# A change to a kernel

A Trainium2 kernel in raw Bass. Each change is traced through the code before it is run; then its result is given, and at the end why.

## The inputs

From the reference program:

~~~python
kernel_name = 'mk_gps_d1_gnn_r8_305a37'
~~~

The reference program's inputs, by name, type and shape:

~~~text
x: float32 [12500, 256]
src: int32 [200000]
dst: int32 [200000]
L0_gnn_weight: float32 [256, 256]
L0_gnn_attn_l: float32 [4, 64]
L0_gnn_attn_r: float32 [4, 64]
L0_mix_Wq: float32 [256, 256]
L0_mix_Wk: float32 [256, 256]
L0_mix_Wv: float32 [256, 256]
L0_mix_Wm: float32 [256, 256]
L0_mix_W1: float32 [512, 512]
L0_mix_W2: float32 [512, 256]
L0_mix_g1: float32 [256]
L0_mix_b1: float32 [256]
L0_mix_g2: float32 [256]
L0_mix_b2: float32 [256]
L0_ffn_sW1: float32 [256, 256]
L0_ffn_sb1: float32 [256]
L0_ffn_sW2: float32 [256, 128]
L0_ffn_sb2: float32 [128]
L0_ffn_sW3: float32 [128, 256]
L0_ffn_sb3: float32 [256]
L0_ffn_eW1: float32 [4, 256, 128]
L0_ffn_eb1: float32 [4, 128]
L0_ffn_eW2: float32 [4, 128, 64]
L0_ffn_eb2: float32 [4, 64]
L0_ffn_eW3: float32 [4, 64, 256]
L0_ffn_eb3: float32 [4, 256]
L0_ffn_gW: float32 [256, 4]
L0_ffn_gb: float32 [4]
~~~

## The kernel

This version passes the check below. Parts that the changes do not touch are left out, as marked.

~~~python
from contextlib import ExitStack
import concourse.bass as bass
from concourse import mybir
F32 = mybir.dt.float32
F32R = mybir.dt.float32r
I32 = mybir.dt.int32
ALU = mybir.AluOpType
ACT = mybir.ActivationFunctionType
AXX = mybir.AxisListType.X
N_NODES = 12500
C = 256
HEADS, HEAD_CH = 4, 64
MIX_HEADS, MIX_CH = 8, 32
EXPERTS, TOPK = 4, 2
LN_EPS, ATT_EPS = 1e-5, 1e-6
P = 128
R = 125
T = 4
GR = R * T
NG = N_NODES // GR
CK = C // P
BANK = 512
XT_W = C + HEADS
XA_W = XT_W + HEADS
KX_W = C + 2
QUAD = 32
SPRAY = 112
W_AT, W_TOTAL = {}, 0
for _name, _chunks, _cols in (("Wq", 2, 256), ("W1", 4, 512), ("W2", 4, 256), ("sW1", 2, 256), ("sW2", 2, 128),
                              ("sW3", 1, 256), ("eW1", 8, 128), ("eW2", 4, 128), ("eW3", 2, 256)):
    W_AT[_name] = (W_TOTAL, _cols)
    W_TOTAL += _chunks * _cols
SEMAPHORES = (
    "base", "den", "den_rows", "dx", "e1_lo", "e1_mm", "e1_relu", "e2_hi", "e2_lo", "e2_mm", "e2_relu", "e2g",
    "g_hi", "g_split", "gate_rows", "gates", "gath0", "gath1", "gb", "gnn", "gw", "h_lo", "h_mm", "h_relu", "hb_mm", "ident", "lg", "lg_mm", "lt_mm",
    "idx0", "idx1", "k_exp", "k_hi", "k_mm", "k_split", "kf", "kvT", "kv_mm", "kx", "kxT", "kxs", "kxt_mm", "mT",
    "mT_hi", "m_mm", "m_norm", "masks", "mt", "mv_m", "mv_x1", "mv_y", "mv_z", "out", "out_mm", "p1_act",
    "p1_dve", "p1_pe", "p1_pool", "q", "q_den", "q_exp", "q_min", "q_mm", "qz", "qz_hi", "rs_m", "rs_x1", "rs_y",
    "rs_z", "s1_lo", "s1_mm", "s1_relu", "s2_lo", "s2_mm", "s2_relu", "scaleT", "scale_t", "soft_exp", "soft_sub",
    "st0", "st1", "t", "tab0", "tab1", "tables", "top_exp", "w2", "w2_mean", "w_first", "w_hi", "w_later", "w_lo",
    "w_split1", "xT_free", "xl0", "xl1", "xo0", "xo1", "x0", "x1", "x1T", "x1T_hi", "x1t", "x_split", "xmid", "xn1", "xr_hi",
    "xr_ones", "xt_mm", "xts", "y", "y0", "y1", "zT", "zf", "z_hi", "z_norm", "zeroed", "zt",
)
FIRST_LOADS, LATER_LOADS = 4, 30
def gps_layer(nc, A):
    ctx = ExitStack()
    with ctx:
        def sb(name, shape, dt=F32, stack=ctx):
            return stack.enter_context(nc.sbuf_tensor(name, shape, dt))
        S = {name: ctx.enter_context(nc.semaphore("s_" + name)) for name in SEMAPHORES}
        def due(count):
            return not isinstance(count, int) or count > 0
        table_xt = nc.dram_tensor("table_xt", [N_NODES, XT_W], F32)
        table_al = nc.dram_tensor("table_al", [N_NODES, HEADS], F32)
        xt_rows = table_xt.ap().rearrange("(g p j) n -> g p (j n)", p=R, j=T)
        al_rows = table_al.ap().rearrange("(g p j) n -> g p (j n)", p=R, j=T)
        xT_hi_rows = nc.dram_tensor("xT_hi_table", [NG, P, CK * GR], F32).ap()
        xT_lo_rows = nc.dram_tensor("xT_lo_table", [NG, P, CK * GR], F32).ap()
        rn_rows = nc.dram_tensor("rn_table", [NG, R, 2 * T], F32).ap()
        x_rows = A["x"].rearrange("(g p j) n -> g p (j n)", p=R, j=T)
        out_rows = A["out"].rearrange("(g p j) n -> g p (j n)", p=R, j=T)
        def flat(t):
            return t[:].rearrange("p j n -> p (j n)")
        src_rows = A["src"][0:N_NODES].rearrange("(g p j) -> g p j", p=R, j=T)
        dst_rows = A["dst"][0:N_NODES].rearrange("(g p j) -> g p j", p=R, j=T)
        ident = sb("ident", [P, P])
        w_hi = sb("w_hi", [P, W_TOTAL], F32R)
        w_lo = sb("w_lo", [P, W_TOTAL], F32R)
        out_bias = sb("out_bias", [P, C], F32R)
# ... lines 70 to 74 left out
        b2_bc = sb("b2_bc", [R, C])
        h_bias = sb("h_bias", [P, 4])
        s1_bias = sb("s1_bias", [P, 2])
        e1_bias = sb("e1_bias", [P, EXPERTS])
        s2_bias = sb("s2_bias", [P, 1])
        e2_bias = sb("e2_bias", [P, 2])
        beats = sb("beats", [R, EXPERTS, 2, EXPERTS])
        neg_half = sb("neg_half", [R, T])
        eps = sb("eps", [R, T])
        scale_rows = sb("scale_rows", [R, T, P])
        rn1 = [sb(f"rn1_{n}", [R, 2, T]) for n in range(2)]
        rn2 = [sb(f"rn2_{n}", [R, 2, T]) for n in range(2)]
        xb = [sb(f"xb{n}", [R, T, C]) for n in range(2)]
        bn = [sb(f"bn_{n}", [R, T, 6]) for n in "xmyz"]
        mv = [sb(f"mv_{n}", [R, T, 2]) for n in "xmyzv"]
        rs = [sb(f"rs_{n}", [R, T]) for n in "xmyzv"]
        nm = [sb(f"nm_{n}", [R, T]) for n in "xmyzv"]
        veps = [sb(f"veps_{n}", [R, T]) for n in "xmyzv"]
        nmean = [sb(f"nmean_{n}", [R, T]) for n in "xmyzv"]
        LX, LM, LY, LZ = (0, 4), 1, 2, 3
# ... lines 95 to 107 left out
        ctx1 = ExitStack()
# ... lines 109 to 111 left out
        wx_hi = sb("wx_hi", [P, CK, XA_W], F32R, stack=ctx1)
        wx_lo = sb("wx_lo", [P, CK, XA_W], F32R, stack=ctx1)
        x1T_hi = [sb(f"x1T_hi{n}", [P, CK, GR], F32R, stack=ctx1) for n in range(2)]
        x1T_lo = [sb(f"x1T_lo{n}", [P, CK, GR], F32R, stack=ctx1) for n in range(2)]
        wv = sb("wv", [P, CK, C], stack=ctx1)
        wm = sb("wm", [P, CK, C], stack=ctx1)
        g1_col = sb("g1_col", [P, CK], stack=ctx1)
        b1_col = sb("b1_col", [P, CK], stack=ctx1)
        ob_raw = sb("ob_raw", [P, C], stack=ctx1)
        ob_hi = sb("ob_hi", [P, C], F32R, stack=ctx1)
        w2_nmean = sb("w2_nmean", [P, 4], stack=ctx1)
        head_mask = sb("head_mask", [P, P], stack=ctx1)
        gw_raw = sb("gw_raw", [P, CK, EXPERTS], stack=ctx1)
        xn1 = [sb(f"xn1_{n}", [R, T, C], stack=ctx1) for n in range(2)]
        xr_hi = [sb(f"xr_hi{n}", [R, T, KX_W], F32R, stack=ctx1) for n in range(2)]
        xr_lo = [sb(f"xr_lo{n}", [R, T, KX_W], F32R, stack=ctx1) for n in range(2)]
        kf = [sb(f"kf{n}", [R, T, C], stack=ctx1) for n in range(2)]
        k_hi = [sb(f"k_hi{n}", [R, T, C], F32R, stack=ctx1) for n in range(2)]
        k_lo = [sb(f"k_lo{n}", [R, T, C], F32R, stack=ctx1) for n in range(2)]
        xts = [sb(f"xts{n}", [R, T, XT_W], stack=ctx1) for n in range(2)]
        als = [sb(f"als{n}", [R, T, HEADS], stack=ctx1) for n in range(2)]
        kx = sb("kx", [P, CK, KX_W], stack=ctx1)
        kxT = w_raw[:, 0:CK * C].rearrange("p (c n) -> p c n", c=CK)
        kvT = sb("kvT", [P, CK, P], stack=ctx1)
# ... lines 136 to 139 left out
        scaleT = sb("scaleT", [P, GR], F32R)
# ... lines 141 to 169 left out
        top_e = sb("top_e", [R, T, EXPERTS])
        top_s = sb("top_s", [R, T])
        top_hi = sb("top_hi", [R, T, EXPERTS], F32R)
# ... lines 173 to 175 left out
        psum = ctx.enter_context(nc.psum_tensor("psum", [P, 8, BANK], F32))
        def colT(b, n=None):
            return psum[:, b, 0:GR] if n is None else psum[:, b:b + n, 0:GR]
        def rowt(b, j):
            return psum[0:R, b + j // 2, (j % 2) * C:(j % 2 + 1) * C]
        def rows4(b):
            return psum[0:R, b:b + 2, :].rearrange("p b (j n) -> p (b j) n", j=2)
        def wslice(t, name, chunk, lo=0, n=None):
            at, cols = W_AT[name]
            at += chunk * cols + lo
            return t[:, at:at + (cols if n is None else n)]
        def split_mm(pe, out, w, x, first, last):
            (wh, wl), (xh, xl) = w, x
            pe.matmul(out, wh, xh, start=first, stop=False)
            pe.matmul(out, wh, xl, start=False, stop=False)
            return pe.matmul(out, wl, xh, start=False, stop=last)
        block = ctx.enter_context(nc.Block())
        def steps(eng, step, first, last):
            turns = (last - first) // 2
            with eng.Fori(first, first + 2 * turns, 2) as i:
                step(i, first % 2)
                step(i + 1, (first + 1) % 2)
            for i in range(first + 2 * turns, last):
                step(i, i % 2)
        def dma16(v, par):
            return 16 * (v // 2 + 1) if isinstance(v, int) else 8 * (v - par) + 16
        def sixteenths(dma, out, in_, sem):
            dma.dma_start(out[0:SPRAY], in_[0:SPRAY]).then_inc(S[sem], 16)
            dma.dma_start(out[SPRAY:R], in_[SPRAY:R]).then_inc(S[sem], 16)
        def load_idx(sp, v, par):
            sp.dma_start(idx[par][:, 0, :], src_rows[v]).then_inc(S[f"idx{par}"], 16)
            sp.dma_start(idx[par][:, 1, :], dst_rows[v]).then_inc(S[f"idx{par}"], 16)
        def wr(name, chunks):
            at, cols = W_AT[name]
            return w_raw[:, at:at + chunks * cols].rearrange("p (c n) -> p c n", c=chunks)
        def rows_of(name):
            return A[name].rearrange("(c p) n -> p c n", p=P)
        def column(name):
            return A[name].rearrange("(c p) -> p c", p=P)
# ... lines 215 to 219 left out
        def enter_phase2(eng):
            eng.wait_ge(S["p1_pe"], 1)
            eng.wait_ge(S["p1_act"], 1)
            eng.wait_ge(S["p1_dve"], 1)
            eng.wait_ge(S["p1_pool"], 1)
            eng.wait_ge(S["tables"], 1)
        @block.sync
        def _(sp):
            def load_x(v, par, prefix):
                sixteenths(sp, flat(xb[par]), x_rows[v], f"{prefix}{par}")
            def store_xT(v, par):
                sp.wait_ge(S["x1T"], v + 1)
                sp.dma_start(xT_hi_rows[v], flat(x1T_hi[par]).bitcast(F32)).then_inc(S[f"xo{par}"], 16)
                sp.dma_start(xT_lo_rows[v], flat(x1T_lo[par]).bitcast(F32)).then_inc(S[f"xo{par}"], 16)
                sixteenths(sp, rn_rows[v], flat(rn1[par]), f"xo{par}")
            def load_xT(v, par):
                sp.dma_start(flat(xT_hi[par]).bitcast(F32), xT_hi_rows[v]).then_inc(S[f"xl{par}"], 16)
                sp.dma_start(flat(xT_lo[par]).bitcast(F32), xT_lo_rows[v]).then_inc(S[f"xl{par}"], 16)
            def load_rn(v, par):
                sixteenths(sp, flat(rn2[par]), rn_rows[v], f"y{par}")
# ... lines 240 to 249 left out
            def load(to, of):
                sp.dma_start(to, of, allow_slow_non_contiguous=True).then_inc(S["w_later"], 16)
            def load_weights(v):
# ... lines 253 to 281 left out
                    load(e2_bias[:], A["L0_ffn_eb2"].rearrange("e g -> (e g)").rearrange("(q p) -> p q", p=P))
                elif v == 13:
                    load(g2_bc[:], A["L0_mix_g2"].partition_broadcast(R))
                    load(b2_bc[:], A["L0_mix_b2"].partition_broadcast(R))
                elif v == 14:
                    sp.wait_ge(S["zeroed"], 1)
                    for e in range(EXPERTS):
                        load(ew2_halves[:, e, e % 2, :], A["L0_ffn_eW2"][e])
                elif v in (15, 16, 17):
                    at = 32 * (v - 15)
                    load(ob_raw[at:at + EXPERTS, :], A["L0_ffn_eb3"])
                    load(ob_raw[at + EXPERTS:at + EXPERTS + 1, :], A["L0_ffn_sb3"].rearrange("(o n) -> o n", o=1))
            def phase1(v, par):
                if not isinstance(v, int) or v + 3 < NG:
                    sp.wait_ge(S["xn1"], T * (v + 2))
                    load_x(v + 3, 1 - par, "x")
                elif v + 2 <= NG:
                    sp.wait_ge(S["xn1"], T * (v + 2))
                    load_x((v + 3) % 2, (v + 3) % 2, "y")
                    load_idx(sp, (v + 3) % 2, (v + 3) % 2)
                if isinstance(v, int) and v == NG - 3:
                    sp.wait_ge(S["xo0"], 4 * dma16(NG - 3, 0))
                    load_xT(0, 0)
                    load_rn(0, 0)
                if isinstance(v, int) and v == NG - 2:
                    sp.wait_ge(S["xo1"], 4 * dma16(NG - 2, 1))
                    load_rn(1, 1)
                if not isinstance(v, int) or v + 1 < NG:
                    store_xT(v + 1, 1 - par)
                sp.wait_ge(S["xts"], 2 * (v + 1))
                sixteenths(sp, xt_rows[v], flat(xts[par]), f"tab{par}")
                sixteenths(sp, al_rows[v], flat(als[par]), f"tab{par}")
# ... lines 314 to 324 left out
            def phase2(i, par, a=True, c=True, more=True, next_xT=True):
                if next_xT:
                    sp.wait_ge(S["xT_free"], i)
                    load_xT(i + 1, 1 - par)
                if a and more:
                    sp.wait_ge(S[f"gath{par}"], 8 * dma16(i, par))
                    load_idx(sp, i + 2, par)
                if c:
                    if due(i - 1):
                        sp.wait_ge(S["out"], i - 1)
                    sixteenths(sp, out_rows[i - 2], flat(xmid[par]), f"st{par}")
                if a and more:
                    sp.wait_ge(S["t"], i + 1)
                    load_x(i + 2, par, "y")
                    load_rn(i + 2, par)
# ... lines 340 to 347 left out
        def _(pe):
            def transposes(src, b, done, norm=None, before=0):
                for j in range(T):
                    if norm is not None:
                        pe.wait_ge(S[norm], before + j + 1)
                    for c in range(CK):
                        last = pe.transpose(psum[:, b + c, j * R:(j + 1) * R], src[:, j, c * P:(c + 1) * P],
                                            ident[0:R, 0:R])
                last.then_inc(S[done], 1)
            def tile(t, c, j):
                return t[:, c, j * R:(j + 1) * R]
            def p1_transpose(v, par):
                if due(v):
                    pe.wait_ge(S["x1T"], v)
                transposes(xn1[par], 0, "x1t", "xn1", T * v)
            def p1_k(v, par):
                pe.wait_ge(S["x1T"], v + 1)
                if due(v):
                    pe.wait_ge(S["kf"], v)
                for j in range(T):
                    for c in range(CK):
                        last = split_mm(pe, rowt(2, j), (tile(x1T_hi[par], c, j), tile(x1T_lo[par], c, j)),
                                        (wk_hi[:, c, :], wk_lo[:, c, :]), c == 0, c == CK - 1)
                last.then_inc(S["k_mm"], 1)
            def p1_table(v, par, pair):
                if due(2 * v + pair):
                    pe.wait_ge(S["xts"], 2 * v + pair)
                for j in (2 * pair, 2 * pair + 1):
                    for c in range(CK):
                        last = split_mm(pe, psum[0:R, 4 + j % 2, 0:XA_W],
                                        (tile(x1T_hi[par], c, j), tile(x1T_lo[par], c, j)),
                                        (wx_hi[:, c, :], wx_lo[:, c, :]), c == 0, c == CK - 1)
                last.then_inc(S["xt_mm"], 1)
            def p1_kx(v, par, pair, first=False, last=False):
                if pair == 0:
                    pe.wait_ge(S["k_split"], v + 1)
                    pe.wait_ge(S["x_split"], v + 1)
                for j in (2 * pair, 2 * pair + 1):
                    for q in range(CK):
                        end = split_mm(pe, psum[:, 6 + q, 0:KX_W],
                                       (k_hi[par][:, j, q * P:(q + 1) * P], k_lo[par][:, j, q * P:(q + 1) * P]),
                                       (xr_hi[par][:, j, :], xr_lo[par][:, j, :]),
                                       first and j == 0, last and j == T - 1)
                if pair == 1:
                    end.then_inc(S["kx"], 1)
            def phase1(v, par, kx=True, more=True):
                p1_k(v, par)
                if more:
                    p1_transpose(v + 1, 1 - par)
                for pair in range(2):
                    p1_table(v, par, pair)
                    if kx:
                        p1_kx(v - 1, 1 - par, pair, first=isinstance(v, int) and v == 1)
            def hidden(name, chunk, o, b, x, n=CK):
                for c in range(n):
                    last = split_mm(pe, colT(b), (wslice(w_hi, name, chunk + c, o * P, P),
                                                  wslice(w_lo, name, chunk + c, o * P, P)),
                                    (x[0][:, c, :], x[1][:, c, :]), c == 0, c == n - 1)
                return last
            def p2_q(i, par):
                pe.wait_ge(S[f"xl{par}"], 2 * dma16(i, par))
                for q in range(CK):
                    last = hidden("Wq", 0, q, 6 + q, (xT_hi[par], xT_lo[par]))
                last.then_inc(S["q_mm"], 1)
            def p2_den(i):
                pe.wait_ge(S["q"], i + 1)
                for q in range(CK):
                    for j in range(T):
                        last = pe.matmul(psum[j * QUAD:(j + 1) * QUAD, 6, 0:R], kden[:, q, :], tile(qf, q, j),
                                         start=q == 0, stop=q == CK - 1)
                last.then_inc(S["den"], 1)
            pe.wait_ge(S["ident"], 1)
            p1_transpose(0, 0)
            pe.wait_ge(S["w_split1"], 1)
# ... lines 422 to 451 left out
            def w1_part(half, o, b, x):
                for c in range(CK):
                    k = 2 * half + c
                    last = split_mm(pe, colT(b), (wslice(w_hi, "W1", k, o * P, P), wslice(w_lo, "W1", k, o * P, P)),
                                    (x[0][:, c, :], x[1][:, c, :]), k == 0, k == 3)
                return last
# ... lines 458 to 468 left out
                        last = split_mm(pe, rowt(0, j), (tile(h_hi, k, j), tile(h_lo, k, j)),
                                        (wslice(w_hi, "W2", k), wslice(w_lo, "W2", k)), k == 0, k == 3)
                last.then_inc(S["w2"], 1)
            def phase2(i, par, a=True, b=True, c=True, started=False):
                xT, mT, zT = (xT_hi[par], xT_lo[par]), (mT_hi, mT_lo), (z_hi, z_lo)
                xT_old = (xT_hi[1 - par], xT_lo[1 - par])
                def transpose_scales():
                    if due(i - 1):
                        pe.wait_ge(S["gate_rows"], i - 1)
                    for j in range(T):
                        last = pe.transpose(psum[:, 5, j * R:(j + 1) * R], scale_rows[:, j, :], ident[0:R, 0:R])
                    last.then_inc(S["scale_t"], 1)
                def logits_of_z():
                    pe.wait_ge(S["zf"], i - 1)
                    for c in range(CK):
                        for j in range(T):
                            last = pe.matmul(psum[j * QUAD:(j + 1) * QUAD, 1, 0:R], gate_w[:, c, :], tile(zf, c, j),
                                             start=c == 0, stop=c == CK - 1)
                    return last
                def hidden_of_xn():
                    w1_part(0, 0, 4, xT)
                    w1_part(0, 1, 5, xT)
# ... lines 491 to 525 left out
                if c:
# ... lines 527 to 529 left out
                    for e in range(EXPERTS):
                        if e == 2:
                            pe.wait_ge(S["s1_relu"], 2 * (i - 2) + 1)
                            pe.transpose(psum[0:R, 5, 0:P], logitsT[:], ident[:]).then_inc(S["lt_mm"], 1)
                        hidden("eW1", 2 * e, 0, 1 + e, zT).then_inc(S["e1_mm"], 1)
                if b and not c:
# ... lines 536 to 543 left out
                if a:
                    pe.wait_ge(S["den_rows"], i + 1)
                    for q in range(CK):
                        pe.matmul(colT(6 + q), den_sel[:, q, :], rdenT[:], start=True, stop=True).then_inc(S["dx"], 1)
                if c:
                    if due(i - 1):
# ... lines 550 to 561 left out
                    if due(i - 1):
                        pe.wait_ge(S["scaleT"], i - 1)
                    if due(i - 1):
                        pe.wait_ge(S["s2_relu"], i - 1)
# ... lines 566 to 611 left out
        def _(act):
            def normalize(out, src, which, done):
                for j in range(T):
                    act.activation(out[:, j, :], src(j), ACT.Identity, bias=nm[which][:, j:j + 1],
                                   scale=rs[which][:, j:j + 1]).then_inc(S[done], 1)
            def p1_norm(v, par):
                act.wait_ge(S["rs_x1"], v + 1)
                if due(v - 1):
                    act.wait_ge(S["x1t"], v - 1)
                if due(v - 1):
                    act.wait_ge(S["x_split"], v - 1)
                normalize(xn1[par], lambda j: xb[par][:, j, :], LX[par], "xn1")
            def p1_copyT(v, par):
                act.wait_ge(S["x1t"], v + 1)
                if due(2 * (v - 1)):
                    act.wait_ge(S["xt_mm"], 2 * (v - 1))
                if due(4 * dma16(v - 2, par)):
                    act.wait_ge(S[f"xo{par}"], 4 * dma16(v - 2, par))
                act.activation(x1T_hi[par][:], colT(0, 2), ACT.Copy).then_inc(S["x1T_hi"], 1)
            def phase1(v, par, more=2):
                act.wait_ge(S["k_mm"], v + 1)
                if due(v - 1):
                    act.wait_ge(S["k_split"], v - 1)
                act.activation(kf[par][:], rows4(2), ACT.Exp).then_inc(S["k_exp"], 1)
                if more >= 1:
                    p1_copyT(v + 1, 1 - par)
                for pair in range(2):
                    act.wait_ge(S["xt_mm"], 2 * v + pair + 1)
                    if pair == 0:
                        if due(4 * dma16(v - 2, par)):
                            act.wait_ge(S[f"tab{par}"], 4 * dma16(v - 2, par))
                    act.activation(als[par][:, 2 * pair:2 * pair + 2, :], psum[0:R, 4:6, XT_W:XA_W], ACT.Copy)
                    act.activation(xts[par][:, 2 * pair:2 * pair + 2, :], psum[0:R, 4:6, 0:XT_W],
                                   ACT.Copy).then_inc(S["xts"], 1)
                if more >= 2:
                    p1_norm(v + 2, par)
# ... lines 648 to 654 left out
            for v in range(NG - 3, NG):
# ... lines 656 to 665 left out
                lo, hi = plain_parts[v - (NG - 3)]
                act.activation(w_hi[:, lo:hi], w_raw[:, lo:hi], ACT.Copy).then_inc(S["w_hi"], 1)
            def p2_exp(i):
                act.wait_ge(S["q_min"], i + 1)
                act.activation(qf[:], qf[:], ACT.Exp).then_inc(S["q_exp"], 1)
            act.wait_ge(S["kxt_mm"], 1)
            act.activation(kxT[:], psum[:, 4:6, 0:C], ACT.Copy).then_inc(S["kxT"], 1)
            p2_exp(0)
            act.wait_ge(S["p1_pe"], 1)
            act.activation(g_hi[:], psum[:, 5, :].rearrange("p (q n) -> p q n", q=CK),
                           ACT.Copy).then_inc(S["g_hi"], 1)
            act.drain().then_inc(S["p1_act"], 1)
            def relu_split(out, hi, b, bias, count, mm, done):
                if due(count):
                    act.wait_ge(S[mm], count)
                act.activation(out, colT(b), ACT.Relu, bias=bias)
                act.activation(hi, colT(b), ACT.Relu, bias=bias).then_inc(S[done], 1)
            def copy_scales(i):
                if due(i - 1):
                    act.wait_ge(S["scale_t"], i - 1)
                act.activation(scaleT[:], colT(5), ACT.Copy).then_inc(S["scaleT"], 1)
            def soft_exp(i, a, c):
                act.wait_ge(S["soft_sub"], i + 1)
                part = slice(0 if c else 1, 2 if a else 1)
                act.activation(soft_e[:, part, :, :], soft[:, part, :, :], ACT.Exp).then_inc(S["soft_exp"], 1)
            def phase2(i, par, a=True, b=True, c=True, started=False):
                if b:
                    if due(i):
                        act.wait_ge(S["mt"], i)
                    act.activation(mT_hi[:], colT(0, 2), ACT.Copy).then_inc(S["mT_hi"], 1)
                if c:
                    if due(i - 1):
# ... lines 698 to 704 left out
                for o in range(2):
# ... lines 706 to 708 left out
                    if c and o == 0:
                        if due(i - 1):
                            act.wait_ge(S["zt"], i - 1)
                        act.activation(z_hi[:], colT(0, 2), ACT.Copy).then_inc(S["z_hi"], 1)
                if c:
                    act.wait_ge(S["zT"], i - 1)
                    act.activation(zf[:], colT(0, 2), ACT.Copy).then_inc(S["zf"], 1)
                if b:
                    if due(2 * (i - 2)):
# ... lines 718 to 721 left out
                if c:
                    if due(i - 2):
                        act.wait_ge(S["s2_lo"], i - 2)
                    for o in range(2):
                        relu_split(relu[2][:, o, :], s1_hi[:, o, :], 5 if o == 0 else 0, s1_bias[:, o:o + 1],
                                   2 * (i - 2) + o + 1, "s1_mm", "s1_relu")
                        if o == 0:
                            act.wait_ge(S["lg_mm"], i - 1)
                            act.activation(logitsT[:], psum[:, 1, 0:R], ACT.Copy).then_inc(S["lg"], 1)
                if a and not started:
                    p2_exp(i)
                if c:
# ... lines 734 to 748 left out
                    if due(i - 1):
                        act.wait_ge(S["gates"], i - 1)
                    act.activation(top_e[:], soft_e[:, 0, :, :], ACT.Exp).then_inc(S["top_exp"], 1)
                if c:
                    copy_scales(i)
                if a:
                    for q in range(CK):
                        act.wait_ge(S["q_den"], 2 * i + q + 1)
                        act.activation(z_hi[:, q, :], qf[:, q, :], ACT.Copy).then_inc(S["qz_hi"], 1)
                if c:
                    if due(i - 1):
# ... lines 760 to 768 left out
                    for q in range(2):
                        if due(2 * (i - 2) + q + 1):
                            act.wait_ge(S["e2g"], 2 * (i - 2) + q + 1)
                        act.activation(h_hi[:, q, :], relu[0][:, q, :], ACT.Copy).then_inc(S["e2_hi"], 1)
                if a:
                    act.wait_ge(S["rs_m"], i + 1)
# ... lines 775 to 785 left out
        def _(dve):
            tt, ts, stt = dve.tensor_tensor, dve.tensor_scalar, dve.scalar_tensor_tensor
            def stats(which, tiles, src):
                for j in tiles:
                    dve.bn_stats(bn[which % 4][:, j, :], src(j))
            def aggregate(which, done):
                dve.drain()
                for j in range(T):
                    last = dve.bn_aggr(mv[which][:, j, :], bn[which % 4][:, j, :])
                last.then_inc(S[done], 1)
            def p1_stats(v, par):
                dve.drain()
                if due(2 * dma16(v, par)):
                    dve.wait_ge(S[f"x{par}"], 2 * dma16(v, par))
                if due(v - 1):
                    dve.wait_ge(S["rs_x1"], v - 1)
                stats(LX[par], range(T), lambda j: xb[par][:, j, :])
                aggregate(LX[par], "mv_x1")
# ... lines 804 to 816 left out
            dve.drain()
            tt(wx_lo[:], wx_raw[:], wx_hi[:], ALU.subtract).then_inc(S["w_split1"], 1)
            def p1_lowT(v, par):
                dve.wait_ge(S["x1T_hi"], v + 1)
                tt(x1T_lo[par][:], colT(0, 2), x1T_hi[par][:], ALU.subtract).then_inc(S["x1T"], 1)
            def phase1(v, par, more=2):
                if due(v - 1):
                    dve.wait_ge(S["kx"], v - 1)
                dve.wait_ge(S["xn1"], T * (v + 1))
                if isinstance(v, int) and v < 2:
                    dve.wait_ge(S["xr_ones"], 1)
                dve.tensor_copy(xr_hi[par][:, :, 0:C], xn1[par][:]).then_inc(S["xr_hi"], 1)
                if more >= 2:
                    p1_stats(v + 2, par)
                dve.wait_ge(S["k_exp"], v + 1)
                ts(kf[par][:], kf[par][:], 1.0, None, ALU.min)
                dve.drain()
                stt(kf[par][:], rows4(2), 1.0, kf[par][:], ALU.add, ALU.max).then_inc(S["kf"], 1)
                if more >= 1:
                    p1_lowT(v + 1, 1 - par)
                dve.drain()
                dve.tensor_copy(k_hi[par][:], kf[par][:]).then_inc(S["k_hi"], 1)
# ... lines 839 to 842 left out
            steps(dve, phase1, 2, NG - 3)
            w2 = w_raw[:, W_AT["W2"][0]:W_AT["W2"][0] + 4 * C].rearrange("p (k n) -> p k n", k=4)
            def small_constants():
                dve.memset(head_mask[:], 0.0)
                dve.drain()
                for h in range(P // MIX_CH):
                    dve.memset(head_mask[h * MIX_CH:(h + 1) * MIX_CH, h * MIX_CH:(h + 1) * MIX_CH], 1.0)
                dve.wait_ge(S["w_later"], 16 * LATER_LOADS)
                for e in range(EXPERTS):
                    tt(gate_sel[:, e // 2, e % 2 * HEAD_CH:(e % 2 + 1) * HEAD_CH],
                       ident[:, e:e + 1].broadcast_to([P, HEAD_CH]),
                       ident[:, 32 + e:33 + e].broadcast_to([P, HEAD_CH]), ALU.add)
                dve.wait_ge(S["zeroed"], 1)
                dve.tensor_copy(gate_w[:, :, 0:EXPERTS], gw_raw[:])
                for at in (0, 32):
                    dve.tensor_copy(out_bias[at:at + EXPERTS + 1, :], ob_raw[at:at + EXPERTS + 1, :])
                dve.tensor_copy(ob_hi[64:64 + EXPERTS + 1, :], ob_raw[64:64 + EXPERTS + 1, :])
                dve.reduce_sum(w2_nmean[:], w2, AXX)
                dve.drain()
                ts(w2_nmean[:], w2_nmean[:], -1.0 / C, None, ALU.mult).then_inc(S["w2_mean"], 1)
                tt(out_bias[64:64 + EXPERTS + 1, :], ob_raw[64:64 + EXPERTS + 1, :], ob_hi[64:64 + EXPERTS + 1, :],
                   ALU.subtract)
            def second_parts(n):
                dve.wait_ge(S["w_hi"], n + 1)
                lo, hi = plain_parts[n]
                tt(w_lo[:, lo:hi], w_raw[:, lo:hi], w_hi[:, lo:hi], ALU.subtract).then_inc(S["w_lo"], 1)
                if n == 1:
                    for k in range(4):
                        stt(wslice(w_lo, "W2", k), wslice(w_raw, "W2", k), w2_nmean[:, k:k + 1],
                            wslice(w_hi, "W2", k), ALU.add, ALU.subtract)
            def p2_feature(i):
                dve.wait_ge(S["q_mm"], i + 1)
                if due(2 * i):
                    dve.wait_ge(S["qz_hi"], 2 * i)
                ts(qf[:], colT(6, 2), 0.0, None, ALU.min).then_inc(S["q_min"], 1)
                dve.wait_ge(S["q_exp"], i + 1)
                stt(qf[:], colT(6, 2), 0.0, qf[:], ALU.max, ALU.add).then_inc(S["q"], 1)
            for v in range(NG - 3, NG):
                phase1(v, v % 2, more=NG - 1 - v)
# ... lines 882 to 886 left out
            dve.wait_ge(S["kx"], NG)
            dve.tensor_copy(kx[:], psum[:, 6:8, 0:KX_W]).then_inc(S["kxs"], 1)
            dve.memset(kden[:], 0.0)
            for c in range(CK):
# ... lines 891 to 917 left out
            tt(g_lo[:], psum[:, 5, :].rearrange("p (q n) -> p q n", q=CK), g_hi[:],
               ALU.subtract).then_inc(S["g_split"], 1)
            dve.drain().then_inc(S["p1_dve"], 1)
            def soft_chain_in(i, par, a, c):
# ... lines 922 to 935 left out
                dve.drain()
                tt(s, s, m.unsqueeze(3).broadcast_to(s.shape), ALU.subtract).then_inc(S["soft_sub"], 1)
            def soft_views(t, a, c):
                lo, hi = (0 if c else 1), (2 if a else 1)
                return t[:, lo:hi, :, :], soft_s[:, lo:hi, :]
            def soft_chain_out(i, a, c):
                s, m = soft_views(soft_e, a, c)
                dve.wait_ge(S["soft_exp"], i + 1)
                dve.reduce_sum(m, s, AXX)
                dve.drain()
                dve.reciprocal(m, m)
                dve.drain()
                last = tt(s, s, m.unsqueeze(3).broadcast_to(s.shape), ALU.mult)
                if c:
                    last.then_inc(S["gates"], 1)
                dve.drain()
            def compare(i):
                g = soft[:, 0, :, :]
                for n, op in enumerate((ALU.is_ge, ALU.is_gt)):
                    tt(cmpb[:, :, :, n, :], g.unsqueeze(2).broadcast_to([R, T, EXPERTS, EXPERTS]),
                       g.unsqueeze(3).broadcast_to([R, T, EXPERTS, EXPERTS]), op)
                dve.drain()
                cm = cmpb[:].rearrange("p t e n j -> p t (e n j)")
                tt(cm, cm, beats[:].rearrange("p e n j -> p (e n j)").unsqueeze(1).broadcast_to(
                    [R, T, 2 * EXPERTS * EXPERTS]), ALU.mult)
                dve.drain()
                dve.reduce_sum(rank[:], cmpb[:].rearrange("p t e n j -> p t e (n j)"), AXX)
            def top_weights(i):
# ... lines 964 to 966 left out
                if due(i - 2):
                    dve.wait_ge(S["scale_t"], i - 2)
                stt(top_e[:], rank[:], float(TOPK), top_e[:], ALU.is_lt, ALU.mult)
                dve.drain()
                dve.reduce_sum(top_s[:], top_e[:], AXX)
                dve.drain()
                dve.reciprocal(top_s[:], top_s[:])
                dve.drain()
                tt(top_e[:], top_e[:], top_s[:].unsqueeze(2).broadcast_to([R, T, EXPERTS]), ALU.mult)
                dve.drain()
                dve.tensor_copy(top_hi[:], top_e[:])
                dve.drain()
                for at in (0, 64):
                    dve.tensor_copy(scale_rows[:, :, at:at + EXPERTS], top_hi[:])
                tt(scale_rows[:, :, 32:32 + EXPERTS], top_e[:], top_hi[:], ALU.subtract).then_inc(S["gate_rows"], 1)
            def one_over_den(i):
                dve.wait_ge(S["den"], i + 1)
                rden = psum[:, 6, P:P + R]
                ts(rden, psum[:, 6, 0:R], ATT_EPS, None, ALU.add)
                dve.drain()
                dve.reciprocal(rden, rden)
                dve.drain()
                dve.tensor_copy(rden_hi[:, 0:R], rden)
                dve.drain()
                for j in range(T):
                    part = slice(j * QUAD, (j + 1) * QUAD)
                    last = stt(rdenT[part, j * R:(j + 1) * R], rden_hi[part, 0:R], low_rows[part, QUAD:QUAD + 1],
                               rden[part, :], ALU.mult, ALU.add)
                last.then_inc(S["den_rows"], 1)
            def y_stats_end(i):
                if due(2 * i):
                    dve.wait_ge(S["w2"], 2 * i)
                stats(LY, (2, 3), lambda j: rowt(0, j))
                aggregate(LY, "mv_y")
            def residual(v, par, tiles):
                if 0 in tiles:
                    if due(4 * dma16(v, par)):
                        dve.wait_ge(S[f"y{par}"], 4 * dma16(v, par))
                for j in tiles:
                    last = stt(base[:, j, :], xb[par][:, j, :], rn2[par][:, 0, j:j + 1], b2_bc[:], ALU.mult, ALU.add)
                if T - 1 in tiles:
                    last.then_inc(S["t"], 1)
# ... lines 1009 to 1023 left out
            def phase2(i, par, a=True, b=True, c=True, more=True, started=False):
                if b:
                    residual(i - 1, 1 - par, (0,))
                    if due(i):
                        dve.wait_ge(S["mT_hi"], i)
                    tt(mT_lo[:], colT(0, 2), mT_hi[:], ALU.subtract).then_inc(S["mT"], 1)
                    graph_layer(i - 1, 1 - par)
                if c:
                    if due(i - 1):
                        dve.wait_ge(S["z_hi"], i - 1)
                    tt(z_lo[:], colT(0, 2), z_hi[:], ALU.subtract).then_inc(S["zT"], 1)
                if b:
                    residual(i - 1, 1 - par, (1, 2, 3))
# ... lines 1037 to 1054 left out
                if a:
                    for q in range(CK):
                        dve.wait_ge(S["dx"], 2 * i + q + 1)
                        tt(qf[:, q, :], qf[:, q, :], colT(6 + q), ALU.mult).then_inc(S["q_den"], 1)
                    for q in range(CK):
                        dve.wait_ge(S["qz_hi"], 2 * i + q + 1)
# ... lines 1061 to 1064 left out
                if c:
# ... lines 1066 to 1069 left out
                    for q in range(2):
                        tt(relu[0][:, q, :], relu[0][:, q, :], colT(4 + q), ALU.mult).then_inc(S["e2g"], 1)
                if a:
                    if due(i):
# ... lines 1074 to 1084 left out
                if b:
# ... lines 1086 to 1094 left out
                    if due(i):
                        dve.wait_ge(S["base"], i)
                    tt(xmid[1 - par][:], xmid[1 - par][:], base[:], ALU.add).then_inc(S["xmid"], 1)
                    dve.drain()
                    if due(i - 1):
# ... lines 1100 to 1104 left out
                    soft_chain_in(i, par, a, c)
                    soft_chain_out(i, a, c)
                if c:
                    if due(i - 1):
                        dve.wait_ge(S["out_mm"], i - 1)
                    tt(xmid[par][:], xmid[par][:], rows4(2), ALU.add).then_inc(S["out"], 1)
            enter_phase2(dve)
            dve.wait_ge(S["masks"], 1)
            dve.memset(rdenT[:].bitcast(F32), 0.0)
            phase2(0, 0, b=False, c=False, started=True)
            phase2(1, 1, c=False)
            dve.wait_ge(S["gw"], 16)
            phase2(2, 0)
            steps(dve, phase2, 3, NG - 1)
            phase2(NG - 1, (NG - 1) % 2, more=False)
            phase2(NG, NG % 2, a=False)
            phase2(NG + 1, (NG + 1) % 2, a=False, b=False)
        @block.gpsimd
        def _(pool):
            ptt, pts = pool.tensor_tensor, pool.tensor_scalar
            def rstd(which, mvs, count, done, plus_one=None):
                if due(count):
                    pool.wait_ge(S[mvs], count)
                ptt(veps[which][:], mv[which][:, :, 1], eps[:], ALU.add)
                pts(nmean[which][:], mv[which][:, :, 0], -1.0, None, ALU.mult)
                pool.drain()
                ptt(rs[which][:], veps[which][:], neg_half[:], ALU.pow)
                pool.drain()
                if plus_one is not None:
                    pts(plus_one, rs[which][:], 1.0, None, ALU.add)
                ptt(nm[which][:], nmean[which][:], rs[which][:], ALU.mult).then_inc(S[done], 1)
            pool.memset(ident[:], 0.0)
            pool.memset(neg_half[:], -0.5)
            pool.memset(eps[:], LN_EPS)
            pool.drain()
            pool.affine_select(out=ident[:], in_=ident[:], compare_op=ALU.not_equal, fill=1.0, base=0,
                               pattern=[[-1, P]], channel_multiplier=1).then_inc(S["ident"], 1)
            rstd(LX[0], "mv_x1", 1, "rs_x1", plus_one=rn1[0][:, 0, :])
            pool.memset(ew2_raw, 0.0)
            pool.memset(gate_w[:], 0.0)
            pool.memset(out_bias[:].bitcast(F32), 0.0).then_inc(S["zeroed"], 1)
            for n in range(2):
                pool.memset(xr_hi[n][:, :, C:C + 1].bitcast(F32), 1.0)
                pool.memset(xr_hi[n][:, :, C + 1:C + 2].bitcast(F32), 0.0)
                last = pool.memset(xr_lo[n][:, :, C:C + 2].bitcast(F32), 0.0)
            last.then_inc(S["xr_ones"], 1)
            def p1_rstd(v, par):
                if due(T * (v - 1)):
                    pool.wait_ge(S["xn1"], T * (v - 1))
                if due(4 * dma16(v - 2, par)):
                    pool.wait_ge(S[f"xo{par}"], 4 * dma16(v - 2, par))
                rstd(LX[par], "mv_x1", v + 1, "rs_x1", plus_one=rn1[par][:, 0, :])
            def phase1(v, par, more=True):
                pool.wait_ge(S["xr_hi"], v + 1)
                if due(v - 1):
                    pool.wait_ge(S["kx"], v - 1)
                ptt(xr_lo[par][:, :, 0:C], xn1[par][:], xr_hi[par][:, :, 0:C], ALU.subtract).then_inc(S["x_split"], 1)
                if more:
                    p1_rstd(v + 2, par)
                pool.wait_ge(S["k_hi"], v + 1)
                ptt(k_lo[par][:], kf[par][:], k_hi[par][:], ALU.subtract).then_inc(S["k_split"], 1)
            p1_rstd(1, 1)
            phase1(0, 0)
            pool.memset(beats[:], 1.0)
            pool.memset(scale_rows[:], 0.0)
            pool.drain()
            for at in (0, 64):
                pool.memset(scale_rows[:, :, at + EXPERTS:at + EXPERTS + 1], 1.0)
            for n, sign in ((0, 1), (1, -1)):
                last = pool.affine_select(out=beats[:, :, n, :], in_=beats[:, :, n, :], compare_op=ALU.is_gt, fill=0.0,
                                          base=0, pattern=[[sign, EXPERTS], [-sign, EXPERTS]], channel_multiplier=0)
            last.then_inc(S["masks"], 1)
            phase1(1, 1)
            steps(pool, phase1, 2, NG - 3)
            for v in range(NG - 3, NG):
                phase1(v, v % 2, more=v + 2 < NG)
            pool.drain().then_inc(S["p1_pool"], 1)
            def gathers(par, tiles):
                for j in tiles:
                    pool.indirect_dma_start(xg[par][:, j, :], None, table_xt.ap(), bass.IndirectOffsetOnAxis(
                        idx[par][:, 1, j:j + 1], 0)).then_inc(S[f"gath{par}"], 16)
                    pool.indirect_dma_start(ag[par][:, j, :], None, table_al.ap(), bass.IndirectOffsetOnAxis(
                        idx[par][:, 0, j:j + 1], 0)).then_inc(S[f"gath{par}"], 16)
            def low(out, src, hi, done):
                ptt(out, src, hi, ALU.subtract).then_inc(S[done], 1)
            def phase2(i, par, a=True, b=True, c=True, more=True):
                ahead = a and more and b
                if a:
                    if not isinstance(i, int) or i > 1:
                        gathers(par, (2, 3))
                    else:
                        pool.wait_ge(S[f"idx{par}"], 2 * dma16(i, par))
                        gathers(par, range(T))
                if b:
                    for n in range(2):
                        if due(4 * (i - 1) + 2 * n + 2):
                            pool.wait_ge(S["h_relu"], 4 * (i - 1) + 2 * n + 2)
                        low(h_lo[:, 2 * n:2 * n + 2, :], relu[n][:], h_hi[:, 2 * n:2 * n + 2, :], "h_lo")
                if c:
                    if due(2 * (i - 1)):
                        pool.wait_ge(S["s1_relu"], 2 * (i - 1))
                    low(s1_lo[:], relu[2][:], s1_hi[:], "s1_lo")
                if b:
                    if due(i):
                        pool.wait_ge(S["t"], i)
                    if due(i):
                        pool.wait_ge(S["gnn"], i)
                    if ahead:
                        pool.wait_ge(S[f"idx{1 - par}"], 2 * dma16(i + 1, 1 - par))
                    bv = base[:].rearrange("p j (h d) -> p j h d", h=HEADS)
                    ptt(bv, bv, gnn[:].unsqueeze(2).broadcast_to([R, T, HEADS, HEAD_CH]),
                        ALU.add).then_inc(S["base"], 1)
                    if ahead:
                        gathers(1 - par, (0, 1))
                if c:
                    pool.wait_ge(S["gate_rows"], i - 1)
                    for n in range(2):
                        if due(4 * (i - 2) + 2 * n + 2):
                            pool.wait_ge(S["e1_relu"], 4 * (i - 2) + 2 * n + 2)
                        low(e1_lo[:, 2 * n:2 * n + 2, :], relu[n][:], e1_hi[:, 2 * n:2 * n + 2, :], "e1_lo")
                if c:
                    if due(i - 1):
                        pool.wait_ge(S["s2_relu"], i - 1)
                    low(s2_lo[:], relu[2][:, 0, :], s2_hi[:], "s2_lo")
                if b:
                    if due(i - 1):
                        pool.wait_ge(S["y"], i - 1)
                    rstd(LY, "mv_y", i, "rs_y")
                if a:
                    if due(T * i):
                        pool.wait_ge(S["m_norm"], T * i)
                    rstd(LM, "mv_m", i + 1, "rs_m")
                if b:
                    if due(T * (i - 1)):
                        pool.wait_ge(S["z_norm"], T * (i - 1))
                    rstd(LZ, "mv_z", i, "rs_z")
# ... lines 1241 to 1248 left out
_INS = ["x", "src", "dst", "L0_gnn_weight", "L0_gnn_attn_l", "L0_gnn_attn_r", "L0_mix_Wq", "L0_mix_Wk", "L0_mix_Wv",
# ... lines 1250 to 1252 left out
def kernel(**inputs):
# ... lines 1254 to 1258 left out
    for name in _INS:
        a = np.ascontiguousarray(inputs[name])
        arrays[f"in_{name}"] = a
        aps[name] = nc.dram_tensor(f"in_{name}", a.shape, mybir.dt.from_np(a.dtype), kind="ExternalInput").ap()
    aps["out"] = nc.dram_tensor("out_0", (N_NODES, C), F32, kind="ExternalOutput").ap()
# ... lines 1264 to 1267 left out
~~~

## The check

Each version is built for the chip and then run in the instruction-level simulator with its race detector on. The run must end, and the outputs must be finite and agree with the reference within bounds. A version can fail by a data race, a semaphore race, a deadlock, NaN or inf, wrong values, a read of memory that it has not written, or a refusal by the build. The simulator fills memory that was never written with NaN and refuses most reads of bytes that still belong to an earlier tile. The race detector takes semaphore waits and drains, with what follows from them, as order. Queue order serves between TensorE's matmuls and transposes, except in the row-tile case below; on another engine it does not order a compute instruction's write after an earlier compute instruction's read, whatever the distance. It also counts as data races, when nothing orders them, two engines on one PSUM bank and 32-partition quadrant, reads included; two matmuls from different row tiles of one tiling mode into one bank and quadrant; and two Pool instructions in which different Q7 cores both read or both write the same 16 partitions, the cores being counted from each operand's start partition. A wait on an engine's compute instruction covers its earlier compute instructions. Most reads of SBUF or PSUM bytes last written under another tensor's name are refused, padding included.

## Change 1, to the kernel above

~~~diff
--- before.py
+++ after.py
@@ -25,6 +25,7 @@
 KX_W = C + 2
 QUAD = 32
 SPRAY = 112
+PARTS = (0, 8, 16)
 W_AT, W_TOTAL = {}, 0
 for _name, _chunks, _cols in (("Wq", 2, 256), ("W1", 4, 512), ("W2", 4, 256), ("sW1", 2, 256), ("sW2", 2, 128),
                               ("sW3", 1, 256), ("eW1", 8, 128), ("eW2", 4, 128), ("eW3", 2, 256)):
@@ -81,7 +82,7 @@
         beats = sb("beats", [R, EXPERTS, 2, EXPERTS])
         neg_half = sb("neg_half", [R, T])
         eps = sb("eps", [R, T])
-        scale_rows = sb("scale_rows", [R, T, P])
+        scale_rows = sb("scale_rows", [R, T, QUAD])
         rn1 = [sb(f"rn1_{n}", [R, 2, T]) for n in range(2)]
         rn2 = [sb(f"rn2_{n}", [R, 2, T]) for n in range(2)]
         xb = [sb(f"xb{n}", [R, T, C]) for n in range(2)]
@@ -120,6 +121,7 @@
         ob_raw = sb("ob_raw", [P, C], stack=ctx1)
         ob_hi = sb("ob_hi", [P, C], F32R, stack=ctx1)
         w2_nmean = sb("w2_nmean", [P, 4], stack=ctx1)
+        third = sb("third", [P, 1], stack=ctx1)
         head_mask = sb("head_mask", [P, P], stack=ctx1)
         gw_raw = sb("gw_raw", [P, CK, EXPERTS], stack=ctx1)
         xn1 = [sb(f"xn1_{n}", [R, T, C], stack=ctx1) for n in range(2)]
@@ -288,7 +290,7 @@
                     for e in range(EXPERTS):
                         load(ew2_halves[:, e, e % 2, :], A["L0_ffn_eW2"][e])
                 elif v in (15, 16, 17):
-                    at = 32 * (v - 15)
+                    at = PARTS[v - 15]
                     load(ob_raw[at:at + EXPERTS, :], A["L0_ffn_eb3"])
                     load(ob_raw[at + EXPERTS:at + EXPERTS + 1, :], A["L0_ffn_sb3"].rearrange("(o n) -> o n", o=1))
             def phase1(v, par):
@@ -475,9 +477,7 @@
                 def transpose_scales():
                     if due(i - 1):
                         pe.wait_ge(S["gate_rows"], i - 1)
-                    for j in range(T):
-                        last = pe.transpose(psum[:, 5, j * R:(j + 1) * R], scale_rows[:, j, :], ident[0:R, 0:R])
-                    last.then_inc(S["scale_t"], 1)
+                    pe.transpose(psum[:, 5, 0:R], flat(scale_rows), ident[0:R, 0:R]).then_inc(S["scale_t"], 1)
                 def logits_of_z():
                     pe.wait_ge(S["zf"], i - 1)
                     for c in range(CK):
@@ -683,7 +683,10 @@
             def copy_scales(i):
                 if due(i - 1):
                     act.wait_ge(S["scale_t"], i - 1)
-                act.activation(scaleT[:], colT(5), ACT.Copy).then_inc(S["scaleT"], 1)
+                for j in range(T):
+                    last = act.activation(scaleT[0:QUAD, j * R:(j + 1) * R], psum[j * QUAD:(j + 1) * QUAD, 5, 0:R],
+                                          ACT.Copy)
+                last.then_inc(S["scaleT"], 1)
             def soft_exp(i, a, c):
                 act.wait_ge(S["soft_sub"], i + 1)
                 part = slice(0 if c else 1, 2 if a else 1)
@@ -849,19 +852,20 @@
                     dve.memset(head_mask[h * MIX_CH:(h + 1) * MIX_CH, h * MIX_CH:(h + 1) * MIX_CH], 1.0)
                 dve.wait_ge(S["w_later"], 16 * LATER_LOADS)
                 for e in range(EXPERTS):
+                    hi, lo = PARTS[0] + e, PARTS[1] + e
                     tt(gate_sel[:, e // 2, e % 2 * HEAD_CH:(e % 2 + 1) * HEAD_CH],
-                       ident[:, e:e + 1].broadcast_to([P, HEAD_CH]),
-                       ident[:, 32 + e:33 + e].broadcast_to([P, HEAD_CH]), ALU.add)
+                       ident[:, hi:hi + 1].broadcast_to([P, HEAD_CH]),
+                       ident[:, lo:lo + 1].broadcast_to([P, HEAD_CH]), ALU.add)
+                dve.reduce_sum(third[:], ident[:, PARTS[2]:PARTS[2] + 8], AXX)
+                dve.tensor_copy(ob_hi[0:QUAD, :], ob_raw[0:QUAD, :])
                 dve.wait_ge(S["zeroed"], 1)
                 dve.tensor_copy(gate_w[:, :, 0:EXPERTS], gw_raw[:])
-                for at in (0, 32):
-                    dve.tensor_copy(out_bias[at:at + EXPERTS + 1, :], ob_raw[at:at + EXPERTS + 1, :])
-                dve.tensor_copy(ob_hi[64:64 + EXPERTS + 1, :], ob_raw[64:64 + EXPERTS + 1, :])
+                dve.drain()
+                ts(third[:], third[:], -1.0, None, ALU.mult)
                 dve.reduce_sum(w2_nmean[:], w2, AXX)
                 dve.drain()
                 ts(w2_nmean[:], w2_nmean[:], -1.0 / C, None, ALU.mult).then_inc(S["w2_mean"], 1)
-                tt(out_bias[64:64 + EXPERTS + 1, :], ob_raw[64:64 + EXPERTS + 1, :], ob_hi[64:64 + EXPERTS + 1, :],
-                   ALU.subtract)
+                stt(out_bias[0:QUAD, :], ob_hi[0:QUAD, :], third[0:QUAD, :], ob_raw[0:QUAD, :], ALU.mult, ALU.add)
             def second_parts(n):
                 dve.wait_ge(S["w_hi"], n + 1)
                 lo, hi = plain_parts[n]
@@ -976,9 +980,10 @@
                 dve.drain()
                 dve.tensor_copy(top_hi[:], top_e[:])
                 dve.drain()
-                for at in (0, 64):
+                for at in (PARTS[0], PARTS[2]):
                     dve.tensor_copy(scale_rows[:, :, at:at + EXPERTS], top_hi[:])
-                tt(scale_rows[:, :, 32:32 + EXPERTS], top_e[:], top_hi[:], ALU.subtract).then_inc(S["gate_rows"], 1)
+                at = PARTS[1]
+                tt(scale_rows[:, :, at:at + EXPERTS], top_e[:], top_hi[:], ALU.subtract).then_inc(S["gate_rows"], 1)
             def one_over_den(i):
                 dve.wait_ge(S["den"], i + 1)
                 rden = psum[:, 6, P:P + R]
@@ -1111,6 +1116,7 @@
             enter_phase2(dve)
             dve.wait_ge(S["masks"], 1)
             dve.memset(rdenT[:].bitcast(F32), 0.0)
+            dve.memset(scaleT[:].bitcast(F32), 0.0)
             phase2(0, 0, b=False, c=False, started=True)
             phase2(1, 1, c=False)
             dve.wait_ge(S["gw"], 16)
@@ -1142,6 +1148,7 @@
             rstd(LX[0], "mv_x1", 1, "rs_x1", plus_one=rn1[0][:, 0, :])
             pool.memset(ew2_raw, 0.0)
             pool.memset(gate_w[:], 0.0)
+            pool.memset(ob_raw[0:QUAD, :], 0.0)
             pool.memset(out_bias[:].bitcast(F32), 0.0).then_inc(S["zeroed"], 1)
             for n in range(2):
                 pool.memset(xr_hi[n][:, :, C:C + 1].bitcast(F32), 1.0)
@@ -1168,7 +1175,7 @@
             pool.memset(beats[:], 1.0)
             pool.memset(scale_rows[:], 0.0)
             pool.drain()
-            for at in (0, 64):
+            for at in (PARTS[0], PARTS[2]):
                 pool.memset(scale_rows[:, :, at + EXPERTS:at + EXPERTS + 1], 1.0)
             for n, sign in ((0, 1), (1, -1)):
                 last = pool.affine_select(out=beats[:, :, n, :], in_=beats[:, :, n, :], compare_op=ALU.is_gt, fill=0.0,
~~~

### Trace

1. The hunks, in order.
- `PARTS = (0, 8, 16)` is new.
- `scale_rows` goes from [125, 4, 128] to [125, 4, 32].
- `third` [128, 1] is new, on ctx1.
- The `ob_raw` loads move from rows 0/32/64 to rows 0/8/16.
- PE: four transposes into bank 5 become one.
- ACT: one copy of `colT(5)` becomes four quadrant copies into `scaleT[0:32]`.
- DVE `small_constants`: `gate_sel` columns, `third`, `ob_hi`, `out_bias`.
- DVE `top_weights`: columns 0, 16 and 8.
- DVE: memset of `scaleT` at phase 2 entry.
- Pool: memset of `ob_raw[0:32]` before `zeroed`; the ones of `scale_rows` at columns 4 and 20.

2. Column layout. EXPERTS is 4, so each part takes 5 entries: 0..4, 8..12, 16..20. None overlap, and all lie below 32. `scale_rows` holds hi in 0..3, 1.0 in 4, lo in 8..11, 0 in 12, hi in 16..19, 1.0 in 20, and zeros from `pool.memset(scale_rows[:], 0.0)` elsewhere. The old layout was the same with offsets 0, 32, 64. The ones are written after a Pool drain, and `masks` covers them for DVE.

3. The transpose. `flat(scale_rows)` is [125, 4*32 = 128], and `ident[0:R, 0:R]` is 125 square. The output is [128, 125], matching `psum[:, 5, 0:R]`, 500 bytes in one bank. Partition 32j+k holds column k of tile j. Is that what ACT takes? For j=0 it reads partitions 0..31 into `scaleT[0:32, 0:125]`; for j=3, partitions 96..127 into columns 375..499. The shapes are [32, 125] on both sides, starting at quadrant boundaries. Input and output start in different quadrants for j=1..3; each operand has its own start address and the channel count is one 32. The Trainium skill gives no ScalarE restriction against this. All 128 partitions read were written by the transpose.

4. Bank 5 ordering. PE increments `scale_t` on the sole transpose, and ACT waits for i-1 before its four reads. ACT increments `scaleT` on the fourth copy. ScalarE is a strict FIFO, and a wait on an instruction covers its earlier ones, so `pe.wait_ge(S["scaleT"], i - 1)` covers all four. No count changes: one increment per step for each semaphore. The later users of bank 5 keep their positions. At i=2, the values are 1 and 1; at i=26, the last, they are 25 and 25.

5. Old readers of `scaleT` against the new writes. The `scale_t` increment comes from PE, after the prior step's matmuls in its queue, so ACT's writes in step i follow PE's reads from step i-1. Four instructions in place of one leave this unchanged, and their destination columns are disjoint.

6. `scaleT` rows 32..127. The copies no longer write these. Does a matmul over 128 rows read unwritten bytes? `dve.memset(scaleT[:].bitcast(F32), 0.0)` writes all rows under the same name. Against ACT's first write: the memset precedes DVE's first `gate_rows` increment, PE waits for `gate_rows` 1 before the transpose, and ACT waits for `scale_t` 1. The first call with c is at i=2, so no earlier `copy_scales` can occur. PE's reads follow `scaleT`, covered through the same chain.

7. Does that memset strike bytes still used by phase 1? It follows `enter_phase2`, which waits for `p1_pe`, `p1_act`, `p1_dve`, `p1_pool` and `tables`. Lines 136 to 139, which may close ctx1, and the sync tail that raises `tables` are left out; the printed `rdenT` memset stands beside it under the same waits. Whether the two tensors share bytes with the same phase 1 tensors cannot be seen, so a small uncertainty stays.

8. `ob_raw` initialisation. Pool zeros rows 0..31 before the memset carrying `zeroed`. The loads are at v = 15..17, while `sp.wait_ge(S["zeroed"], 1)` is issued on the same queue at v = 14. A wait on the later Pool instruction covers the earlier memset. Both memsets start at partition 0, so each Q7 core writes its own partitions. The load count stays 2 * 3, so 30 * 16 = 480 is still exact. DMA destinations at partitions 8 and 16 need no quadrant start.

9. DVE reads `ob_raw[0:32]` before its own `zeroed` wait. Is the memset ordered? `dve.wait_ge(S["w_later"], 480)` needs the loads issued after SP's `zeroed` wait, so the memset is ordered transitively. All 32 rows are written. The `ident` columns 16..23 are covered by the same chain, as Pool's `ident` work precedes `zeroed`.

10. `third`. The sum over `ident[:, 16:24]` is 1 on partitions 16..23 and 0 elsewhere. Between it and the in-place `ts` stands `dve.drain()`. Between that `ts` and the final `stt` stands the second `dve.drain()`, which also covers `ob_hi`. The skill warns that a [P, 1] statistic is read stale without separation; here both consumers have a drain.

11. The values of `out_bias`. Rows 0..15: `ob_hi * (-0) + ob_raw` = `ob_raw`, rounded on the F32R write. Rows 16..20: `ob_raw - ob_hi`, the remainder. Rows 21..31 are 0. Rows 32..127 keep Pool's zeros, and the `stt` follows the `zeroed` wait. The product of `scaleT` and `out_bias` is hi*hi + lo*hi + hi*remainder; the shared bias has 1*hi + 0 + 1*remainder. This equals the old sum. All `stt` operands start at partition 0, in SBUF, and the scalar is [32, 1] fp32. `p1_dve` comes after a drain.

12. `gate_sel`: for e = 3, columns 3 and 11 of `ident`, so rows 3 and 11 select hi and lo. `scaleT` carries exactly these. Row 16+e is not chosen, as row 64+e was not before.

13. The writer in `top_weights`: the two copies and `tt` write columns 0..3, 16..19 and 8..11 after a drain, `gate_rows` on the last. The `scale_t` i-2 wait guards the earlier PE read. Its first lines are left out but hold no changed line.

14. Space: `scale_rows` shrinks by 1536 bytes and `third` adds a few bytes, so growth is negative.

15. Weighing. No count, value or bound came out wrong. The riskiest new access is the DVE memset of `scaleT`; its order with ACT is closed by the `gate_rows` to `scale_t` chain, and with phase 1 by `enter_phase2`. The second risk is the quadrant-shifting ACT copy, whose shapes and starts look legal. The forecast is a pass.

Verdict before the run: it passes the check (chance of passing: 88 in 100).

### Result

The version passed the check. It also gave the right result on a Trainium2 chip.

## Why change 1 passed

A near version failed with a data race:

~~~text
RaceCondition: Single-core race (core 0)
READ(third) without proper synchronization with prior op WRITE(third) which is DVE instruction #334, but this READ is only synchronized with DVE instructions through #325.
Prior Instruction I-3551 : DVE TensorReduce out=[dt.float32@third_set:[[1, 128], [1, 1]]] in=[dt.float32@ident_set+16:[[128, 128], [1, 8]]] op=AluOpType.add axis=AxisListType.X 
[cut]
~~~

From that version to this one:

~~~diff
--- before.py
+++ after.py
@@ -861,4 +861,5 @@
                 dve.wait_ge(S["zeroed"], 1)
                 dve.tensor_copy(gate_w[:, :, 0:EXPERTS], gw_raw[:])
+                dve.drain()
                 ts(third[:], third[:], -1.0, None, ALU.mult)
                 dve.reduce_sum(w2_nmean[:], w2, AXX)
~~~

The easiest place to break is the new per-partition scalar `third`. `dve.reduce_sum(third[:], ident[:, PARTS[2]:PARTS[2] + 8], AXX)` writes it, and `ts(third[:], third[:], -1.0, None, ALU.mult)` reads and rewrites it on the same engine. The `dve.drain()` just before the `ts` orders the two.

The near version lacks only that line. Its message names a read of `third` that is not synchronized with the prior TensorReduce, DVE instruction #334, being covered only through #325. The reading instruction is cut from the message. It is the `ts`: the only other reader of `third`, the final `stt`, stands after the second `dve.drain()`, which the near version also has. The two copies and the `zeroed` wait between them did not count as order for that result.

The deciding rule comes from the message and the stated check: semaphore waits and drains give order. The Trainium skill's VectorE page agrees that the per-operation pipeline flush does not make a same-engine read-after-write safe. It also says that one intervening Vector operation removed the stale read in its measurement, and two copies intervene here. No chip run of the near version is shown, so whether it would fail there is open.

The second `dve.drain()`, after the `w2_nmean` reduction, covers the scaled `third` and `ob_hi` before the final `stt`. This version passed the simulator and also gave the right result on the chip.

The trace in hindsight. The forecast was right. Step 10 decided it: it places the first drain between the reduction and the `ts`, and the second between the `ts` and the `stt`, which is the hazard the near run exposed. 

Step 15 ranked the `scaleT` memset and the quadrant-shifting copies as riskier than `third`. The pass and the chip result settle the legality of those copies, left open in step 3, for these shapes. The pass also settles for the checker the doubt in step 7 about phase 1 bytes. Steps 4 and 5 rest in part on left-out `phase2` lines for the other users of bank 5 and the `scaleT` readers, and step 7 on unseen closing lines.

To carry over. When a change adds a small statistic that the same VectorE queue reduces, rescales in place and then uses as a pointer scalar, check for a drain or semaphore wait at each of the two hand-offs; intervening Vector instructions do not satisfy the checker.
